# Source of the squared Q and K projections and the engine ordering around them in the RMS-norm stage of a three-block macaron kernel

A Trainium2 kernel in raw Bass, reviewed for correctness before it was run.

## The reference

~~~python
import numpy as np
import jax
import jax.numpy as jnp
def _softmax(x, axis=-1):
    return jax.nn.softmax(x, axis=axis)
def _gelu(x):
    return jax.nn.gelu(x, approximate=True)
def _silu(x):
    return jax.nn.silu(x)
def _sigmoid(x):
    return jax.nn.sigmoid(x)
def _layernorm(x, axis=-1, eps=1e-05):
    m = jnp.mean(x, axis=axis, keepdims=True)
    v = jnp.var(x, axis=axis, keepdims=True)
    return (x - m) / jnp.sqrt(v + eps)
def _scatter_add(tgt, idx, src, axis=0):
    return tgt.at[idx].add(src)
def _segment_sum(src, seg, n):
    return jax.ops.segment_sum(src, seg, n)
kernel_name = 'mk_macaron_d1_jaxref_r8_c95df2'
def setup_inputs(seed: int=0):
    np.random.seed(seed)
    _w = jnp.asarray
    def _L0_attn_setup():
        import jax, jax.numpy as jnp
        import numpy as np
        D = 128
        H = 16
        HD = D // H
        EPS = 1e-06
        def _rmsnorm(x, w):
            xf = x.astype(jnp.float32)
            var = jnp.mean(xf * xf, axis=-1, keepdims=True)
            return (w * (xf * jax.lax.rsqrt(var + EPS))).astype(x.dtype)
        key = jax.random.key(seed)
        ks = jax.random.split(key, 10)
        B, N = (2, 256)
        s = 0.02
        return {'x': jax.random.normal(ks[0], (B, N, D), jnp.float32), 'Wq': jax.random.normal(ks[1], (D, D + H), jnp.float32) * s, 'bq': jnp.zeros((D + H,), jnp.float32), 'Wk': jax.random.normal(ks[2], (D, D), jnp.float32) * s, 'bk': jnp.zeros((D,), jnp.float32), 'Wv': jax.random.normal(ks[3], (D, D), jnp.float32) * s, 'bv': jnp.zeros((D,), jnp.float32), 'Wo': jax.random.normal(ks[4], (D, D), jnp.float32) * s, 'bo': jnp.zeros((D,), jnp.float32), 'qn_w': jnp.ones((HD,), jnp.float32), 'kn_w': jnp.ones((HD,), jnp.float32)}
    _L0_attn_in = _L0_attn_setup()
    def _L0_ffn_setup():
        import jax, jax.numpy as jnp
        import numpy as np
        N_EMBD = 128
        N_STATE = 512
        key = jax.random.key(seed)
        k_x, k_w1, k_b1, k_w2, k_b2 = jax.random.split(key, 5)
        x = jax.random.normal(k_x, (4, 256, N_EMBD), dtype=jnp.float32)
        w1 = jax.random.normal(k_w1, (N_EMBD, N_STATE), dtype=jnp.float32) * (1.0 / np.sqrt(N_EMBD))
        b1 = jax.random.normal(k_b1, (N_STATE,), dtype=jnp.float32) * 0.02
        w2 = jax.random.normal(k_w2, (N_STATE, N_EMBD), dtype=jnp.float32) * (1.0 / np.sqrt(N_STATE))
        b2 = jax.random.normal(k_b2, (N_EMBD,), dtype=jnp.float32) * 0.02
        return {'x': x, 'w1': w1, 'b1': b1, 'w2': w2, 'b2': b2}
    _L0_ffn_in = _L0_ffn_setup()
    _d = {'L0_attn_x': _L0_attn_in['x'], 'L0_attn_Wq': _L0_attn_in['Wq'], 'L0_attn_bq': _L0_attn_in['bq'], 'L0_attn_Wk': _L0_attn_in['Wk'], 'L0_attn_bk': _L0_attn_in['bk'], 'L0_attn_Wv': _L0_attn_in['Wv'], 'L0_attn_bv': _L0_attn_in['bv'], 'L0_attn_Wo': _L0_attn_in['Wo'], 'L0_attn_bo': _L0_attn_in['bo'], 'L0_attn_qn_w': _L0_attn_in['qn_w'], 'L0_attn_kn_w': _L0_attn_in['kn_w'], 'L0_ffn_w1': _L0_ffn_in['w1'], 'L0_ffn_b1': _L0_ffn_in['b1'], 'L0_ffn_w2': _L0_ffn_in['w2'], 'L0_ffn_b2': _L0_ffn_in['b2']}
    _x0 = _d['L0_attn_x']
    _d['L0_attn_x'] = jax.random.normal(jax.random.fold_in(jax.random.key(seed), 1), (2, 1024, 128), dtype=_x0.dtype)
    del _x0
    return _d
def reference(L0_attn_x, L0_attn_Wq, L0_attn_bq, L0_attn_Wk, L0_attn_bk, L0_attn_Wv, L0_attn_bv, L0_attn_Wo, L0_attn_bo, L0_attn_qn_w, L0_attn_kn_w, L0_ffn_w1, L0_ffn_b1, L0_ffn_w2, L0_ffn_b2):
    def _L0_attn_ref(x, Wq, bq, Wk, bk, Wv, bv, Wo, bo, qn_w, kn_w):
        import jax, jax.numpy as jnp
        import numpy as np
        D = 128
        H = 16
        HD = D // H
        EPS = 1e-06
        def _rmsnorm(x, w):
            xf = x.astype(jnp.float32)
            var = jnp.mean(xf * xf, axis=-1, keepdims=True)
            return (w * (xf * jax.lax.rsqrt(var + EPS))).astype(x.dtype)
        B, N, _ = x.shape
        qg = x @ Wq + bq
        Q, gate = (qg[..., :D], qg[..., D:])
        K = x @ Wk + bk
        V = x @ Wv + bv
        Q = Q.reshape(B, N, H, HD).transpose(0, 2, 1, 3)
        K = K.reshape(B, N, H, HD).transpose(0, 2, 1, 3)
        V = V.reshape(B, N, H, HD).transpose(0, 2, 1, 3)
        Q = _rmsnorm(Q, qn_w)
        K = _rmsnorm(K, kn_w)
        scores = jnp.einsum('bhqd,bhkd->bhqk', Q, K) / jnp.sqrt(jnp.float32(HD))
        attn = jax.nn.softmax(scores.astype(jnp.float32), axis=-1).astype(Q.dtype)
        out = jnp.einsum('bhqk,bhkd->bhqd', attn, V)
        out = out.transpose(0, 2, 1, 3)
        out = out * jax.nn.sigmoid(gate)[..., None]
        out = out.reshape(B, N, D)
        return out @ Wo + bo
    def _L0_ffn_ref(x, w1, b1, w2, b2):
        import jax, jax.numpy as jnp
        import numpy as np
        N_EMBD = 128
        N_STATE = 512
        h = jax.nn.gelu(jnp.einsum('bse,eh->bsh', x, w1) + b1, approximate=False)
        return jnp.einsum('bsh,he->bse', h, w2) + b2
    x = L0_attn_x
    x = x + 0.5 * _L0_ffn_ref(_layernorm(x, axis=-1), L0_ffn_w1, L0_ffn_b1, L0_ffn_w2, L0_ffn_b2)
    x = x + _L0_attn_ref(_layernorm(x, axis=-1), L0_attn_Wq, L0_attn_bq, L0_attn_Wk, L0_attn_bk, L0_attn_Wv, L0_attn_bv, L0_attn_Wo, L0_attn_bo, L0_attn_qn_w, L0_attn_kn_w)
    x = x + 0.5 * _L0_ffn_ref(_layernorm(x, axis=-1), L0_ffn_w1, L0_ffn_b1, L0_ffn_w2, L0_ffn_b2)
    return x
_drawn_inputs = setup_inputs
def setup_inputs(seed=0):
    import zlib
    import numpy as np
    out = dict(_drawn_inputs(seed))
    spreads = {'L0_attn_bq': (0.0, 0.8),
     'L0_attn_bk': (0.0, 0.8),
     'L0_attn_bv': (0.0, 0.8),
     'L0_attn_bo': (0.0, 0.1),
     'L0_attn_qn_w': (1.0, 0.6),
     'L0_attn_kn_w': (1.0, 0.6)}
    factors = {'L0_attn_Wq': 8.0,
     'L0_attn_Wk': 8.0,
     'L0_attn_Wv': 8.0,
     'L0_attn_Wo': 5.772,
     'L0_ffn_b1': 5.068,
     'L0_ffn_b2': 3.329}
    for name, (base, spread) in spreads.items():
        noise = np.random.default_rng([zlib.crc32(name.encode()), seed]).standard_normal(out[name].shape)
        drawn = base * np.exp(spread * noise) if base else spread * noise
        out[name] = jnp.asarray(drawn.astype(out[name].dtype))
    for name, factor in factors.items():
        out[name] = (out[name] * factor).astype(out[name].dtype)
    return out
~~~

## The kernel before

This version failed with a data race:

~~~text
PsumBankConflict: PSUM bank conflict (core 0): Activation READ(ps) and the earlier DVE READ(ps) both use PSUM bank 6, partitions 0-31, and nothing orders them: the earlier instruction is DVE instruction #104 and engine Activation is only synchronized with DVE instructions through #103. Two engines may not access one 2048-byte PSUM bank within the same 32-partition quadrant at the same time, reads included and whether or not their bytes overlap (here partitions 0-127 on DVE and 0-127 on Activation): the bank is one single-ported RAM per partition and the hardware does not arbitrate. On trn2 the NEFF runs to completion and NRT reports TRAINIUM_NC_ERROR_TYPE_PSUM_COLLISION (NRT_EXEC_COMPLETED_WITH_ERR, code 1004), a colliding read can return corrupted data and a colliding Activation or DVE write is mostly dropped; measured for every pairing of a PE write, an Activation read or write and a DVE read or write in one block, clean across quadrants and across banks. Order the two with a semaphore wait, or put them on different banks. (neuron-cc's scheduler fences such pairs, in a pass concourse does not run; Tile serializes the accesses to each PSUM bank.)
[cut]
~~~

~~~python
from contextlib import ExitStack
import numpy as np
import concourse.bass as bass
from concourse import mybir
F32 = mybir.dt.float32
BF16 = mybir.dt.bfloat16
I32 = mybir.dt.int32
U32 = mybir.dt.uint32
ALU = mybir.AluOpType
ACT = mybir.ActivationFunctionType
AX_X = mybir.AxisListType.X
LN_EPS = 1e-5
RMS_EPS = 1e-6
SHIFT_SAFE = 30.0
def macaron_kernel(nc, x, Wq, bq, Wk, bk, Wv, bv, Wo, bo, qn_w, kn_w, w1, b1, w2, b2, out):
    P = 128
    B, N, D = x.shape
    H = Wq.shape[1] - D
    HD = D // H
    F = w1.shape[1]
    T = B * N // P
    C = B * N // 512
    TC = T // C
    M = F // P
    assert (P, D, HD, TC, T, M) == (128, 128, 8, 4, 16, 4)
    HG = 4
    G = B * H // HG
    GB = G // B
    KT = N // P
    VW = HD + 1
    PAIRS = G // 2
    PROD = 9 * HD
    SH = 96
    ROWS = SH + 6
    STEPS = 2 * KT
    TILES = 2 * STEPS
    BT = 2 * TILES
    SBUF_OF = [0, 1, 2] * ((BT - 4) // 3) + [0, 1, 0, 2]
    PREV = [max([m for m in range(-BT, n) if SBUF_OF[m % BT] == SBUF_OF[n]]) for n in range(BT)]
    FREE3 = 3
    FREE2 = 2
    RB, QR = 0, 1
    ACC = 6
    LOADS = 13
    with ExitStack() as ctx:
        def sb(name, shape, dt=F32):
            return ctx.enter_context(nc.sbuf_tensor(name, shape, dt))
        def sem(name):
            return ctx.enter_context(nc.semaphore(name))
        ps = ctx.enter_context(nc.psum_tensor("ps", [P, 8, 512], F32))
        w1_sb = sb("w1_sb", [P, F])
        w2_sb = sb("w2_sb", [P, M, D])
        wq_sb = sb("wq_sb", [P, D + H])
        wk_sb = sb("wk_sb", [P, D])
        wv_sb = sb("wv_sb", [P, D])
        wo_sb = sb("wo_sb", [P, D])
        vec_rows = sb("vec_rows", [M + 4, P])
        vec_cols = sb("vec_cols", [P, M + 4])
        b1_col = vec_cols[:, 0:M]
        bq_col, bk_col, qn_col, kn_col = (vec_cols[:, M + n:M + n + 1] for n in range(4))
        qs_col = sb("qs_col", [P, 1])
        b2_row = sb("b2_row", [P, D])
        b2h_row = sb("b2h_row", [P, D])
        bo_row = sb("bo_row", [P, D])
        bv_row = sb("bv_row", [P, D])
        bg_row = sb("bg_row", [P, H])
        qn_row = sb("qn_row", [P, HD])
        kn_row = sb("kn_row", [P, HD])
        ident = sb("ident", [P, P])
        head_mean = sb("head_mean", [P, P])
        eps = sb("eps", [P, 2])
        x_in = sb("x_in", [P, T, D])
        x_b = sb("x_b", [P, T, D])
        x_1 = sb("x_1", [P, T, D])
        x_2 = sb("x_2", [P, T, D])
        y_out = x_in
        x_n = sb("x_n", [P, T, D])
        stats = sb("stats", [P, T, 6])
        mean_var = sb("mean_var", [P, T, 2])
        ln_var = sb("ln_var", [P, T])
        rstd = sb("rstd", [P, T])
        x_nT = sb("x_nT", [P, T * P])
        oT = x_nT
        hT = sb("hT", [P, 2, M, 512])
        qk_sum = sb("qk_sum", [P, 2, 512])
        qk_sq = sb("qk_sq", [P, 2, 512])
        qk_ln = sb("qk_ln", [P, 512])
        qk_r = sb("qk_r", [P, 2, 512])
        qk_n = sb("qk_n", [P, 2, 512])
        qk_rest = sb("qk_rest", [P, 2, 512])
        parts = sb("parts", [P, 2, 3, T * P], BF16)
        v_aug = sb("v_aug", [P, G, KT, HG * VW])
        gate = sb("gate", [P, T, H])
        sig = sb("sig", [P, G, KT, HG])
        r_w = sb("r_w", [P, 4, HD])
        r_col = sb("r_col", [P, 8])
        r_bf = sb("r_bf", [P, 2], BF16)
        r_rows = sb("r_rows", [P, 3, N], BF16)
        flag = sb("flag", [P, 1], I32)
        q_st = [sb(f"q_st{p}", [P, HG, N], BF16) for p in range(2)]
        k_st = [sb(f"k_st{p}", [P, HG, N], BF16) for p in range(2)]
        v_st = [sb(f"v_st{p}", [P, KT, HG * VW]) for p in range(2)]
        probs = sb("probs", [P, 4, 1024])
        acc_sb = sb("acc_sb", [P, 2, 512])
        r_den = sb("r_den", [P, 4, HG])
        fac = sb("fac", [P, 4, HG])
        o_nat = sb("o_nat", [P, T, D])
        mx = sb("mx", [P, HG * KT])
        mx_n = sb("mx_n", [HG * KT, P])
        mx_r = sb("mx_r", [HG * KT, P])
        mx_parts = sb("mx_parts", [HG * KT, 3, P], BF16)
        m_zero = sb("m_zero", [P, N], BF16)
        part_dram = [nc.dram_tensor(f"part_dram{s}", [B, H, 3, HD, N], BF16, kind="Internal").ap() for s in range(2)]
        m_dram = nc.dram_tensor("m_dram", [G, 3, HG * N], BF16, kind="Internal").ap()
        x_loaded = [sem(f"x_loaded{c}") for c in range(C)]
        w1_loaded = sem("w1_loaded")
        w2_loaded = sem("w2_loaded")
        vec_loaded = sem("vec_loaded")
        vec_psum = sem("vec_psum")
        vec_ready = sem("vec_ready")
        attn_w_loaded = sem("attn_w_loaded")
        rows_loaded = sem("rows_loaded")
        r_w_loaded = sem("r_w_loaded")
        wo_loaded = sem("wo_loaded")
        const_step = sem("const_step")
        consts_ready = sem("consts_ready")
        xb_ready = sem("xb_ready")
        xb2_ready = sem("xb2_ready")
        xb3_ready = sem("xb3_ready")
        stats_ready = [sem(f"stats_ready{k}") for k in range(3)]
        rstd_ready = [sem(f"rstd_ready{k}") for k in range(3)]
        xn_ready = [sem(f"xn_ready{k}") for k in range(3)]
        xnT_psum = [sem(f"xnT_psum{k}") for k in range(3)]
        xnT_ready = [sem(f"xnT_ready{k}") for k in range(3)]
        h_psum = [sem(f"h_psum{k}") for k in range(2)]
        h_ready = [sem(f"h_ready{k}") for k in range(2)]
        y_psum = [sem(f"y_psum{k}") for k in range(2)]
        y_used = [sem(f"y_used{k}") for k in range(2)]
        dve_step = sem("dve_step")
        act_step = sem("act_step")
        qk_psum = sem("qk_psum")
        v_psum = sem("v_psum")
        v_used = sem("v_used")
        gate_psum = sem("gate_psum")
        gate_sum = sem("gate_sum")
        gate_exp = sem("gate_exp")
        sig_ready = sem("sig_ready")
        sq_ready = sem("sq_ready")
        sum_ready = sem("sum_ready")
        ms_psum = sem("ms_psum")
        ln_done = sem("ln_done")
        r_ready = sem("r_ready")
        norm_ready = sem("norm_ready")
        parts_ready = sem("parts_ready")
        ones_ready = sem("ones_ready")
        r_known = sem("r_known")
        r_rows_ready = sem("r_rows_ready")
        stacks_clear = sem("stacks_clear")
        parts_stored = sem("parts_stored")
        m_stored = sem("m_stored")
        shift_rows_loaded = sem("shift_rows_loaded")
        ex_loaded = sem("ex_loaded")
        ex_scores = sem("ex_scores")
        ex_max = sem("ex_max")
        ex_mT = sem("ex_mT")
        ex_step = sem("ex_step")
        ex_parts = sem("ex_parts")
        ex_stored = sem("ex_stored")
        stack_loaded = [sem(f"stack_loaded{p}") for p in range(2)]
        stack_used = [sem(f"stack_used{p}") for p in range(2)]
        v_staged = [sem(f"v_staged{p}") for p in range(2)]
        v_st_used = [sem(f"v_st_used{p}") for p in range(2)]
        scores_ready = sem("scores_ready")
        probs_ready = sem("probs_ready")
        pv_done = sem("pv_done")
        acc_copied = sem("acc_copied")
        accT_psum = sem("accT_psum")
        norm_step = sem("norm_step")
        o_ready = sem("o_ready")
        oT_psum = sem("oT_psum")
        oT_ready = sem("oT_ready")
        o_psum = sem("o_psum")
        o_used = sem("o_used")
        out_ready = sem("out_ready")
        out_stored = sem("out_stored")
        x_dram = x.rearrange("b (t p) d -> p (b t) d", p=P)
        out_dram = out.rearrange("b (t p) d -> p (b t) d", p=P)
        def chunk(c):
            return slice(c * TC, (c + 1) * TC)
        def cols(c):
            return slice(c * 512, (c + 1) * 512)
        RSTD_GROUPS = [[[0], [1], [2], [3]], [[0, 1, 2], [3]], [[0], [1, 2, 3]]]
        def rstd_group(stage, c):
            return next(n for n, g in enumerate(RSTD_GROUPS[stage]) if c in g)
        def per_head(w):
            return bass.AP(w.tensor, w.offset, [[0, 1], [0, H], [1, HD]])
        block = ctx.enter_context(nc.Block())
        @block.sync
        def _(sp):
            for c in range(C):
                sp.dma_start(x_in[:, chunk(c), :], x_dram[:, chunk(c), :]).then_inc(x_loaded[c], 16)
                if c == 0:
                    sp.dma_start(w1_sb[:], w1).then_inc(w1_loaded, 16)
                    sp.dma_start(vec_rows[0:M, :], b1.rearrange("(m p) -> m p", p=P)).then_inc(vec_loaded, 16)
                    sp.dma_start(vec_rows[M:M + 1, :], bq[0:D].unsqueeze(0)).then_inc(vec_loaded, 16)
                    sp.dma_start(vec_rows[M + 1:M + 2, :], bk.unsqueeze(0)).then_inc(vec_loaded, 16)
                    sp.dma_start(vec_rows[M + 2:M + 3, :].rearrange("o (h d) -> o h d", d=HD),
                                 per_head(qn_w)).then_inc(vec_loaded, 16)
                    sp.dma_start(vec_rows[M + 3:M + 4, :].rearrange("o (h d) -> o h d", d=HD),
                                 per_head(kn_w)).then_inc(vec_loaded, 16)
            sp.dma_start(w2_sb[:], w2.rearrange("(m p) e -> p m e", p=P)).then_inc(w2_loaded, 16)
            for b in range(B):
                for s in range(2):
                    sp.wait_ge(parts_ready, 2 * (2 * b + 2))
                    for part in range(3):
                        sp.dma_start(part_dram[s][b, :, part], parts[:, s, part, b * N:(b + 1) * N]
                                     ).then_inc(parts_stored, 16)
            sp.wait_ge(stacks_clear, 1)
            sp.dma_start(m_dram.rearrange("g s (j n) -> (g s j) n", j=HG), m_zero[0:G * 3 * HG, :]).then_inc(m_stored, 16)
            sp.wait_ge(r_rows_ready, 1)
            for p in range(2):
                for j in range(HG):
                    sp.dma_start(q_st[p][SH:SH + 3, j, :], r_rows[0:1, :, :]).then_inc(shift_rows_loaded, 16)
            sp.wait_ge(parts_stored, 16 * 6 * B)
            sp.wait_ge(m_stored, 16)
            sp.wait_ge(shift_rows_loaded, 16 * 2 * HG)
            def load_group(g, p, done):
                q, k = (part_dram[s].rearrange("b (g j) s d t -> (b g) s d j t", j=HG) for s in range(2))
                for i in range(3):
                    for n in range(3):
                        rows = slice(HD * (3 * i + n), HD * (3 * i + n + 1))
                        sp.dma_start(q_st[p][rows, :, :], q[bass.ds(g, 1), i].rearrange("g d j t -> (g d) j t")
                                     ).then_inc(done, 16)
                    rows = slice(3 * HD * i, 3 * HD * (i + 1))
                    sp.dma_start(k_st[p][rows, :, :], k[bass.ds(g, 1)].rearrange("g s d j t -> (g s d) j t")
                                 ).then_inc(done, 16)
                sp.dma_start(q_st[p][SH + 3:SH + 6, :, :].rearrange("s j t -> s (j t)"),
                             m_dram[bass.ds(g, 1)].rearrange("g s n -> (g s) n")).then_inc(done, 16)
            sp.wait_ge(r_known, 1)
            large = sp.value_load(flag[0:1, 0:1], min_val=0, max_val=1)
            with sp.If(large > 0):
                with sp.Fori(0, G) as g:
                    sp.wait_ge(ex_scores, g * (HG * KT))
                    load_group(g, 0, ex_loaded)
                    sp.wait_ge(ex_parts, g + 1)
                    sp.dma_start(m_dram[bass.ds(g, 1)].rearrange("g s (u n) -> (g u) s n", u=HG * KT),
                                 mx_parts[:]).then_inc(ex_stored, 16)
                sp.wait_ge(ex_stored, 16 * G)
            with sp.Fori(0, PAIRS) as i:
                for p in range(2):
                    sp.wait_ge(stack_used[p], i)
                    load_group(i * 2 + p, p, stack_loaded[p])
            for c in range(C):
                sp.wait_ge(out_ready, c + 1)
                sp.dma_start(out_dram[:, chunk(c), :], y_out[:, chunk(c), :]).then_inc(out_stored, 16)
            sp.wait_ge(out_stored, 16 * C)
        @block.gpsimd
        def _(pool):
            pool.dma_start(b2_row[:], b2.partition_broadcast(P)).then_inc(rows_loaded, 16)
            pool.dma_start(bo_row[:], bo.partition_broadcast(P)).then_inc(rows_loaded, 16)
            nc.gpsimd.memset(ident[:], 0.0).then_inc(const_step, 1)
            nc.gpsimd.memset(head_mean[:], 1.0 / HD).then_inc(const_step, 1)
            nc.gpsimd.memset(eps[:, 0:1], LN_EPS)
            nc.gpsimd.memset(eps[:, 1:2], RMS_EPS).then_inc(const_step, 1)
            pool.wait_ge(const_step, 3)
            nc.gpsimd.affine_select(out=ident[:], in_=ident[:], compare_op=ALU.not_equal, fill=1.0, base=0,
                                    pattern=[[-1, P]], channel_multiplier=1).then_inc(consts_ready, 1)
            hm = head_mean[:].rearrange("p (h d) -> p h d", d=HD)
            nc.gpsimd.affine_select(out=hm, in_=hm, compare_op=ALU.is_ge, fill=0.0, base=0,
                                    pattern=[[-HD, H], [0, HD]], channel_multiplier=1).then_inc(const_step, 1)
            pool.wait_ge(const_step, 4)
            nc.gpsimd.affine_select(out=hm, in_=hm, compare_op=ALU.is_ge, fill=0.0, base=HD - 1,
                                    pattern=[[HD, H], [0, HD]], channel_multiplier=-1).then_inc(consts_ready, 1)
            pool.wait_ge(rows_loaded, 32)
            nc.gpsimd.tensor_scalar(b2h_row[:], b2_row[:], 0.5, None, ALU.mult).then_inc(const_step, 1)
            pool.wait_ge(const_step, 5)
            for c in range(C):
                pool.wait_ge(x_loaded[c], 16)
                nc.gpsimd.tensor_tensor(x_b[:, chunk(c), :], x_in[:, chunk(c), :],
                                        b2h_row[:].unsqueeze(1).to_broadcast([P, TC, D]), ALU.add).then_inc(xb_ready, 1)
            nc.gpsimd.memset(v_aug[:], 1.0).then_inc(ones_ready, 1)
            for p in range(2):
                nc.gpsimd.memset(q_st[p][:].bitcast(U32), 0)
                nc.gpsimd.memset(k_st[p][:].bitcast(U32), 0)
            nc.gpsimd.memset(m_zero[:].bitcast(U32), 0).then_inc(const_step, 1)
            pool.wait_ge(const_step, 6)
            for p in range(2):
                last = nc.gpsimd.memset(k_st[p][SH:ROWS, :, :], 1.0)
            last.then_inc(stacks_clear, 1)
            pool.wait_ge(stacks_clear, 1)
            for c in range(C):
                pool.wait_ge(y_used[0], c + 1)
                nc.gpsimd.tensor_tensor(x_b[:, chunk(c), :], x_1[:, chunk(c), :],
                                        bo_row[:].unsqueeze(1).to_broadcast([P, TC, D]), ALU.add).then_inc(xb2_ready, 1)
            pool.wait_ge(v_used, C)
            with pool.Fori(0, PAIRS) as i:
                for p in range(2):
                    pool.wait_ge(v_st_used[p], i)
                    nc.gpsimd.tensor_copy(v_st[p][:], v_aug[:, bass.ds(i * 2 + p, 1)].rearrange("p g k v -> p (g k) v")
                                          ).then_inc(v_staged[p], 1)
            for c in range(C):
                pool.wait_ge(o_used, c + 1)
                nc.gpsimd.tensor_tensor(x_b[:, chunk(c), :], x_2[:, chunk(c), :],
                                        b2h_row[:].unsqueeze(1).to_broadcast([P, TC, D]), ALU.add).then_inc(xb3_ready, 1)
        @block.scalar
        def _(act):
            count = [0]
            def done(ins):
                count[0] += 1
                ins.then_inc(act_step, 1)
                act.wait_ge(act_step, count[0])
            act.dma_start(wq_sb[:], Wq).then_inc(attn_w_loaded, 16)
            act.dma_start(wk_sb[:], Wk).then_inc(attn_w_loaded, 16)
            act.dma_start(wv_sb[:], Wv).then_inc(attn_w_loaded, 16)
            act.dma_start(bv_row[:], bv.partition_broadcast(P)).then_inc(attn_w_loaded, 16)
            act.dma_start(bg_row[:], bq[D:D + H].partition_broadcast(P)).then_inc(attn_w_loaded, 16)
            act.dma_start(qn_row[:], qn_w.partition_broadcast(P)).then_inc(r_w_loaded, 16)
            act.dma_start(kn_row[:], kn_w.partition_broadcast(P)).then_inc(r_w_loaded, 16)
            act.dma_start(wo_sb[:], Wo).then_inc(wo_loaded, 16)
            def inverse_std(stage, group):
                t = slice(group[0] * TC, (group[-1] + 1) * TC)
                act.wait_ge(stats_ready[stage], group[-1] + 1)
                done(nc.scalar.activation(ln_var[:, t], mean_var[:, t, 1], ACT.Ln, bias=eps[:, 0:1]))
                nc.scalar.activation(rstd[:, t], ln_var[:, t], ACT.Exp, scale=-0.5).then_inc(rstd_ready[stage], 1)
            def copy_xnT(stage, c):
                act.wait_ge(xnT_psum[stage], c + 1)
                nc.scalar.copy(x_nT[:, cols(c)], ps[:, 4, :]).then_inc(xnT_ready[stage], 1)
            def gelu(f, c):
                if c >= 2:
                    act.wait_ge(y_psum[f], c - 1)
                for m in range(M):
                    act.wait_ge(h_psum[f], M * c + m + 1)
                    nc.scalar.activation(hT[:, c % 2, m, :], ps[:, m, :], ACT.Gelu,
                                         bias=b1_col[:, m:m + 1]).then_inc(h_ready[f], 1)
            act.wait_ge(consts_ready, 2)
            for g in RSTD_GROUPS[0]:
                inverse_std(0, g)
            act.wait_ge(vec_ready, 1)
            copy_xnT(0, 0)
            for c in range(C):
                if c + 1 < C:
                    copy_xnT(0, c + 1)
                gelu(0, c)
            for g in RSTD_GROUPS[1]:
                inverse_std(1, g)
            act.wait_ge(attn_w_loaded, 16 * 5)
            copy_xnT(1, 0)
            for c in range(C):
                for s, b_col in ((0, bq_col), (1, bk_col)):
                    act.wait_ge(qk_psum, 2 * c + s + 1)
                    nc.scalar.activation(qk_sq[:, s, :], ps[:, 6 + s, :], ACT.Square,
                                         bias=b_col[:, 0:1]).then_inc(sq_ready, 1)
                if c + 1 < C:
                    copy_xnT(1, c + 1)
                for s in range(2):
                    act.wait_ge(ms_psum, 2 * c + s + 1)
                    ins = nc.scalar.activation(qk_ln[:], ps[:, 6 + s, :], ACT.Ln, bias=eps[:, 1:2])
                    ins.then_inc(ln_done, 1)
                    act.wait_ge(ln_done, 2 * c + s + 1)
                    if c >= 1:
                        act.wait_ge(norm_ready, 2 * c - 1 + s)
                    nc.scalar.activation(qk_r[:, s, :], qk_ln[:], ACT.Exp, scale=-0.5).then_inc(r_ready, 1)
            act.wait_ge(gate_sum, 1)
            nc.scalar.activation(gate[:], gate[:], ACT.Exp, scale=-1.0).then_inc(gate_exp, 1)
            act.wait_ge(v_used, C)
            act.wait_ge(gate_sum, 1)
            act.sem_inc(probs_ready, FREE3)
            def exp_tiles(i, first, last):
                for n in range(first, last):
                    act.wait_ge(scores_ready, i * BT + n + 1)
                    act.wait_ge(pv_done, i * (BT // 2) + n // 2 - 1 + FREE2)
                    b = SBUF_OF[n]
                    nc.scalar.activation(probs[:, n % 4, :], ps[:, 2 * b:2 * b + 2, :].rearrange("p b n -> p (b n)"),
                                         ACT.Exp).then_inc(probs_ready, 1)
            with act.Fori(0, PAIRS) as i:
                exp_tiles(i, 0, BT)
            def copy_oT(c):
                act.wait_ge(oT_psum, c + 1)
                nc.scalar.copy(oT[:, cols(c)], ps[:, 4, :]).then_inc(oT_ready, 1)
            for c in range(C):
                copy_oT(c)
            for g in RSTD_GROUPS[2]:
                inverse_std(2, g)
            copy_xnT(2, 0)
            for c in range(C):
                if c + 1 < C:
                    copy_xnT(2, c + 1)
                gelu(1, c)
        @block.vector
        def _(dve):
            count = [0]
            def done(ins):
                count[0] += 1
                ins.then_inc(dve_step, 1)
                dve.wait_ge(dve_step, count[0])
            def token_stats(stage, src, c):
                for t in range(c * TC, (c + 1) * TC):
                    last = nc.vector.bn_stats(stats[:, t, :], src[:, t, :])
                done(last)
                for t in range(c * TC, (c + 1) * TC):
                    last = nc.vector.bn_aggr(mean_var[:, t, :], stats[:, t, :])
                last.then_inc(stats_ready[stage], 1)
            def normalise(stage, src, c):
                dve.wait_ge(rstd_ready[stage], rstd_group(stage, c) + 1)
                dve.wait_ge(stats_ready[stage], c + 1)
                for t in range(c * TC, (c + 1) * TC):
                    last = nc.vector.tensor_scalar(x_n[:, t, :], src[:, t, :], mean_var[:, t, 0:1], rstd[:, t:t + 1],
                                                   ALU.subtract, ALU.mult)
                last.then_inc(xn_ready[stage], 1)
            for c in range(C):
                if c == 1:
                    dve.wait_ge(vec_psum, 1)
                    nc.vector.tensor_copy(vec_cols[:], ps[:, 7, 0:M + 4]).then_inc(vec_ready, 1)
                dve.wait_ge(x_loaded[c], 16)
                token_stats(0, x_in, c)
                if c >= 1:
                    normalise(0, x_in, c - 1)
            normalise(0, x_in, C - 1)
            dve.wait_ge(r_w_loaded, 16 * 2)
            dve.wait_ge(vec_ready, 1)
            done(nc.vector.tensor_scalar(qs_col[:], qn_col, float(HD) ** -0.5, None, ALU.mult))
            done(nc.vector.tensor_tensor(r_w[:, 0, :], qn_row[:], kn_row[:], ALU.mult))
            done(nc.vector.tensor_scalar(r_w[:, 1, :], r_w[:, 0, :], -1.0, None, ALU.mult))
            done(nc.vector.tensor_tensor(r_w[:, 2, :], r_w[:, 0, :], r_w[:, 1, :], ALU.max))
            done(nc.vector.reduce_max(r_col[:, 0:1], r_w[:, 2, :], AX_X))
            done(nc.vector.tensor_scalar(r_col[:, 1:2], r_col[:, 0:1], -float(HD) ** 0.5, None, ALU.mult))
            nc.vector.tensor_scalar(flag[:], r_col[:, 1:2], -SHIFT_SAFE, None, ALU.is_lt).then_inc(r_known, 1)
            done(nc.vector.tensor_copy(r_bf[:, 0:1], r_col[:, 1:2]))
            done(nc.vector.tensor_tensor(r_col[:, 2:3], r_col[:, 1:2], r_bf[:, 0:1], ALU.subtract))
            done(nc.vector.tensor_copy(r_bf[:, 1:2], r_col[:, 2:3]))
            done(nc.vector.tensor_tensor(r_col[:, 3:4], r_col[:, 2:3], r_bf[:, 1:2], ALU.subtract))
            for s, part in enumerate((r_bf[0:1, 0:1], r_bf[0:1, 1:2], r_col[0:1, 3:4])):
                last = nc.vector.tensor_copy(r_rows[0:1, s, :], part.to_broadcast([1, N]))
            last.then_inc(r_rows_ready, 1)
            for c in range(C):
                dve.wait_ge(xb_ready, c + 1)
                dve.wait_ge(y_psum[0], c + 1)
                ins = nc.vector.scalar_tensor_tensor(
                    out=x_1[:, chunk(c), :].rearrange("p t d -> p (t d)"), in0=ps[:, 5, :], scalar=0.5,
                    in1=x_b[:, chunk(c), :].rearrange("p t d -> p (t d)"), op0=ALU.mult, op1=ALU.add)
                ins.then_inc(y_used[0], 1)
                dve.wait_ge(y_used[0], c + 1)
                token_stats(1, x_1, c)
            normalise(1, x_1, 0)
            dve.wait_ge(attn_w_loaded, 16 * 5)
            dve.wait_ge(ones_ready, 1)
            for c in range(C):
                for s, b_col in ((0, bq_col), (1, bk_col)):
                    dve.wait_ge(qk_psum, 2 * c + s + 1)
                    nc.vector.tensor_scalar(qk_sum[:, s, :], ps[:, 6 + s, :], b_col[:, 0:1], None,
                                            ALU.add).then_inc(sum_ready, 1)
                if c + 1 < C:
                    normalise(1, x_1, c + 1)
                dve.wait_ge(v_psum, c + 1)
                for tl in range(TC):
                    b, kt = divmod(c * TC + tl, KT)
                    last = nc.vector.tensor_tensor(
                        v_aug[:, b * GB:(b + 1) * GB, kt, :].rearrange("p g (j v) -> p g j v", v=VW)[:, :, :, 0:HD],
                        ps[:, 5, tl * D:(tl + 1) * D].rearrange("p (g j d) -> p g j d", j=HG, d=HD),
                        bv_row[:].rearrange("p (g j d) -> p g j d", j=HG, d=HD), ALU.add)
                last.then_inc(v_used, 1)
                for s, w_col in ((0, qs_col), (1, kn_col)):
                    dve.wait_ge(r_ready, 2 * c + s + 1)
                    nc.vector.scalar_tensor_tensor(out=qk_n[:, s, :], in0=qk_sum[:, s, :], scalar=w_col[:, 0:1],
                                                   in1=qk_r[:, s, :], op0=ALU.mult, op1=ALU.mult
                                                   ).then_inc(norm_ready, 1)
                    dve.wait_ge(norm_ready, 2 * c + s + 1)
                    done(nc.vector.tensor_copy(parts[:, s, 0, cols(c)], qk_n[:, s, :]))
                    done(nc.vector.tensor_tensor(qk_rest[:, s, :], qk_n[:, s, :], parts[:, s, 0, cols(c)],
                                                 ALU.subtract))
                    done(nc.vector.tensor_copy(parts[:, s, 1, cols(c)], qk_rest[:, s, :]))
                    nc.vector.tensor_tensor(parts[:, s, 2, cols(c)], qk_rest[:, s, :], parts[:, s, 1, cols(c)],
                                            ALU.subtract).then_inc(parts_ready, 1)
            dve.wait_ge(gate_psum, 1)
            nc.vector.tensor_tensor(gate[:], ps[:, 0, 0:T * H].rearrange("p (t h) -> p t h", h=H),
                                    bg_row[:].unsqueeze(1).to_broadcast([P, T, H]), ALU.add).then_inc(gate_sum, 1)
            dve.wait_ge(gate_exp, 1)
            done(nc.vector.tensor_scalar(gate[:], gate[:], 1.0, None, ALU.add))
            for b in range(B):
                last = nc.vector.reciprocal(
                    sig[:, b * GB:(b + 1) * GB, :, :],
                    gate[:, b * KT:(b + 1) * KT, :].rearrange("p t (g j) -> p g t j", j=HG))
            last.then_inc(sig_ready, 1)
            dve.wait_ge(r_known, 1)
            large = dve.value_load(flag[0:1, 0:1], min_val=0, max_val=1)
            U = HG * KT
            with dve.If(large > 0):
                with dve.Fori(0, G) as g:
                    for u in range(U):
                        dve.wait_ge(ex_scores, g * U + u + 1)
                        nc.vector.reduce_max(mx[:, u:u + 1], ps[:, 2 * (u % 2):2 * (u % 2) + 2, :]
                                             .rearrange("p b n -> p (b n)"), AX_X).then_inc(ex_max, 1)
                    dve.wait_ge(ex_mT, g + 1)
                    nc.vector.tensor_scalar(mx_n[:], ps[0:U, 4, 0:P], -1.0, None, ALU.mult).then_inc(ex_step, 1)
                    dve.wait_ge(ex_step, g * 4 + 1)
                    dve.wait_ge(ex_stored, g * 16)
                    nc.vector.tensor_copy(mx_parts[:, 0, :], mx_n[:]).then_inc(ex_step, 1)
                    dve.wait_ge(ex_step, g * 4 + 2)
                    nc.vector.tensor_tensor(mx_r[:], mx_n[:], mx_parts[:, 0, :], ALU.subtract).then_inc(ex_step, 1)
                    dve.wait_ge(ex_step, g * 4 + 3)
                    nc.vector.tensor_copy(mx_parts[:, 1, :], mx_r[:]).then_inc(ex_step, 1)
                    dve.wait_ge(ex_step, g * 4 + 4)
                    nc.vector.tensor_tensor(mx_parts[:, 2, :], mx_r[:], mx_parts[:, 1, :],
                                            ALU.subtract).then_inc(ex_parts, 1)
            dve.wait_ge(sig_ready, 1)
            dve.sem_inc(o_ready, FREE2)
            def finish(b, i, k):
                half = k % 2
                bank = ACC + half
                item = (b * (GB // 2) + i) * 4 + k
                g = b * GB + i * 2 + k // 2
                heads = bass.ds((i * 2 + k // 2) * (HG * HD), HG * HD)
                dve.wait_ge(pv_done, item * KT + KT + FREE2)
                nc.vector.tensor_copy(acc_sb[:, half, :], ps[:, bank, :]).then_inc(acc_copied, 1)
                dve.wait_ge(accT_psum, item + 1)
                rows = ps[:, bank, :].rearrange("p (t j v) -> p t j v", j=HG, v=32)
                nc.vector.reciprocal(r_den[:], rows[:, :, :, HD]).then_inc(norm_step, 1)
                dve.wait_ge(norm_step, item * 2 + 1)
                nc.vector.tensor_tensor(fac[:], r_den[:], sig[:, bass.ds(g, 1), 4 * half:4 * half + 4, :]
                                        .rearrange("p g t j -> p (g t) j"), ALU.mult).then_inc(norm_step, 1)
                dve.wait_ge(norm_step, item * 2 + 2)
                nc.vector.tensor_tensor(
                    o_nat[:, bass.ds(b * KT + 4 * half, 4), heads].rearrange("p t (j d) -> p t j d", d=HD),
                    rows[:, :, :, 0:HD], fac[:].unsqueeze(3).to_broadcast([P, 4, HG, HD]),
                    ALU.mult).then_inc(o_ready, 1)
            with dve.Fori(0, B) as b:
                with dve.Fori(0, GB // 2) as i:
                    for k in range(4):
                        finish(b, i, k)
            for c in range(C):
                dve.wait_ge(xb2_ready, c + 1)
                dve.wait_ge(o_psum, c + 1)
                nc.vector.tensor_tensor(x_2[:, chunk(c), :].rearrange("p t d -> p (t d)"), ps[:, 5, :],
                                        x_b[:, chunk(c), :].rearrange("p t d -> p (t d)"), ALU.add).then_inc(o_used, 1)
                dve.wait_ge(o_used, c + 1)
                token_stats(2, x_2, c)
            for c in range(C):
                normalise(2, x_2, c)
            for c in range(C):
                dve.wait_ge(xb3_ready, c + 1)
                dve.wait_ge(y_psum[1], c + 1)
                nc.vector.scalar_tensor_tensor(
                    out=y_out[:, chunk(c), :].rearrange("p t d -> p (t d)"), in0=ps[:, 5, :], scalar=0.5,
                    in1=x_b[:, chunk(c), :].rearrange("p t d -> p (t d)"), op0=ALU.mult, op1=ALU.add
                ).then_inc(out_ready, 1)
        @block.tensor
        def _(pe):
            def transpose_xn(stage, c):
                pe.wait_ge(xn_ready[stage], c + 1)
                if c >= 1:
                    pe.wait_ge(xnT_ready[stage], c)
                for tl in range(TC):
                    last = nc.tensor.transpose(ps[:, 4, tl * P:(tl + 1) * P], x_n[:, c * TC + tl, :], ident[:])
                last.then_inc(xnT_psum[stage], 1)
            def ffn_in(f, stage, c):
                pe.wait_ge(xnT_ready[stage], c + 1)
                for m in range(M):
                    if c >= 1:
                        pe.wait_ge(h_ready[f], M * (c - 1) + m + 1)
                    nc.tensor.matmul(ps[:, m, :], w1_sb[:, m * P:(m + 1) * P], x_nT[:, cols(c)],
                                     start=True, stop=True).then_inc(h_psum[f], 1)
            def ffn_out(f, c, used):
                pe.wait_ge(h_ready[f], M * (c + 1))
                if c >= 1:
                    pe.wait_ge(used, c)
                for tl in range(TC):
                    for m in range(M):
                        last = nc.tensor.matmul(ps[:, 5, tl * D:(tl + 1) * D], hT[:, c % 2, m, tl * P:(tl + 1) * P],
                                                w2_sb[:, m, :], start=(m == 0), stop=(m == M - 1))
                last.then_inc(y_psum[f], 1)
            def ffn(f, stage, used):
                transpose_xn(stage, 0)
                ffn_in(f, stage, 0)
                for c in range(1, C):
                    transpose_xn(stage, c)
                    ffn_in(f, stage, c)
                    ffn_out(f, c - 1, used)
                ffn_out(f, C - 1, used)
            pe.wait_ge(consts_ready, 1)
            pe.wait_ge(vec_loaded, 16 * 5)
            nc.tensor.transpose(ps[:, 7, 0:M + 4], vec_rows[:], ident[0:M + 4, 0:M + 4]).then_inc(vec_psum, 1)
            pe.wait_ge(consts_ready, 2)
            pe.wait_ge(w1_loaded, 16)
            pe.wait_ge(w2_loaded, 16)
            ffn(0, 0, y_used[0])
            pe.wait_ge(attn_w_loaded, 16 * 5)
            pe.wait_ge(y_used[0], C)
            transpose_xn(1, 0)
            for c in range(C):
                pe.wait_ge(xnT_ready[1], c + 1)
                for s, w in ((0, wq_sb[:, 0:D]), (1, wk_sb[:])):
                    if c >= 1:
                        pe.wait_ge(ln_done, 2 * c - 1 + s)
                    nc.tensor.matmul(ps[:, 6 + s, :], w, x_nT[:, cols(c)], start=True, stop=True).then_inc(qk_psum, 1)
                if c >= 1:
                    pe.wait_ge(v_used, c)
                for tl in range(TC):
                    t = c * TC + tl
                    nc.tensor.matmul(ps[:, 0, t * H:(t + 1) * H], x_nT[:, t * P:(t + 1) * P], wq_sb[:, D:D + H],
                                     start=True, stop=True)
                    last = nc.tensor.matmul(ps[:, 5, tl * D:(tl + 1) * D], x_nT[:, t * P:(t + 1) * P], wv_sb[:],
                                            start=True, stop=True)
                last.then_inc(v_psum, 1)
                if c + 1 < C:
                    transpose_xn(1, c + 1)
                for s in range(2):
                    pe.wait_ge(sq_ready, 2 * c + s + 1)
                    pe.wait_ge(sum_ready, 2 * c + s + 1)
                    last = nc.tensor.matmul(ps[:, 6 + s, :], head_mean[:], qk_sq[:, s, :], start=True, stop=True)
                    last.then_inc(ms_psum, 1)
                if c == C - 1:
                    pe.wait_ge(ms_psum, 2 * C)
                    pe.sem_inc(gate_psum, 1)
            pe.wait_ge(v_used, C)
            pe.wait_ge(gate_sum, 1)
            pe.wait_ge(xnT_ready[1], C)
            pe.wait_ge(r_known, 1)
            large = pe.value_load(flag[0:1, 0:1], min_val=0, max_val=1)
            U = HG * KT
            with pe.If(large > 0):
                pe.sem_inc(ex_max, 2)
                with pe.Fori(0, G) as g:
                    pe.wait_ge(ex_loaded, g * (16 * LOADS) + 16 * LOADS)
                    for u in range(U):
                        j, qt = divmod(u, KT)
                        pe.wait_ge(ex_max, g * U + u + 1)
                        for h in range(2):
                            last = nc.tensor.matmul(ps[:, 2 * (u % 2) + h, :], q_st[0][0:ROWS, j, qt * P:(qt + 1) * P],
                                                    k_st[0][0:ROWS, j, h * 512:(h + 1) * 512], start=True, stop=True)
                        last.then_inc(ex_scores, 1)
                    pe.wait_ge(ex_max, g * U + U + 2)
                    nc.tensor.transpose(ps[0:U, 4, 0:P], mx[:], ident[:]).then_inc(ex_mT, 1)
                pe.wait_ge(ex_parts, G)
            pe.sem_inc(pv_done, FREE2)
            def scores(i, n, wait=True):
                p, m = divmod(n % BT, TILES)
                step, jj = divmod(m, 2)
                half, kt = divmod(step, KT)
                if m == 0:
                    pe.wait_ge(stack_loaded[p], (i + n // BT) * (16 * LOADS) + 16 * LOADS)
                pe.wait_ge(probs_ready, i * BT + (n - n % BT) + PREV[n % BT] + 1 + FREE3)
                for u in range(2):
                    j = 2 * jj + u
                    last = nc.tensor.matmul(ps[:, 2 * SBUF_OF[n % BT] + u, :],
                                            k_st[p][0:ROWS, j, kt * P:(kt + 1) * P],
                                            q_st[p][0:ROWS, j, half * 512:(half + 1) * 512], start=True, stop=True)
                last.then_inc(scores_ready, 1)
                if m == TILES - 1:
                    pe.wait_ge(scores_ready, i * BT + n + 1)
                    pe.sem_inc(stack_used[p], 1)
            def weighted(i, s):
                p, step = divmod(s, STEPS)
                half, kt = divmod(step, KT)
                if step == 0:
                    pe.wait_ge(v_staged[p], i + 1)
                if kt == 0:
                    pe.wait_ge(o_ready, i * 4 + 2 * p + half + 1)
                pe.wait_ge(probs_ready, i * BT + 2 * s + 2 + FREE3)
                for j in range(HG):
                    last = nc.tensor.matmul(ps[32 * j:32 * j + VW, ACC + half, :],
                                            v_st[p][:, kt, j * VW:(j + 1) * VW],
                                            probs[:, (2 * s + j // 2) % 4, (j % 2) * 512:(j % 2 + 1) * 512],
                                            start=(kt == 0), stop=(kt == KT - 1))
                last.then_inc(pv_done, 1)
            def turn(i, k):
                half = k % 2
                pe.wait_ge(acc_copied, i * 4 + k + 1)
                for t in range(4):
                    last = nc.tensor.transpose(ps[:, ACC + half, t * P:(t + 1) * P],
                                               acc_sb[:, half, t * P:(t + 1) * P], ident[:])
                last.then_inc(accT_psum, 1)
            def iteration(i, final):
                for s in range(2 * STEPS):
                    more = not (final and s == 2 * STEPS - 1)
                    if more:
                        scores(i, 2 * s + 2)
                    weighted(i, s)
                    if s == STEPS - 1 or s == 2 * STEPS - 1:
                        pe.wait_ge(pv_done, i * (2 * STEPS) + s + 1 + FREE2)
                        pe.sem_inc(v_st_used[s // STEPS], 1)
                    if more:
                        scores(i, 2 * s + 3)
                    if s % KT == 1 and s > KT:
                        turn(i, s // KT - 1)
                turn(i, 3)
            scores(0, 0)
            scores(0, 1)
            with pe.Fori(0, PAIRS - 1) as i:
                iteration(i, False)
            iteration(PAIRS - 1, True)
            pe.wait_ge(wo_loaded, 16)
            pe.wait_ge(o_ready, 2 * G + FREE2)
            for c in range(C):
                if c >= 1:
                    pe.wait_ge(oT_ready, c)
                for tl in range(TC):
                    last = nc.tensor.transpose(ps[:, 4, tl * P:(tl + 1) * P], o_nat[:, c * TC + tl, :], ident[:])
                last.then_inc(oT_psum, 1)
                pe.wait_ge(oT_ready, c + 1)
                if c >= 1:
                    pe.wait_ge(o_used, c)
                for tl in range(TC):
                    t = c * TC + tl
                    last = nc.tensor.matmul(ps[:, 5, tl * D:(tl + 1) * D], oT[:, t * P:(t + 1) * P], wo_sb[:],
                                            start=True, stop=True)
                last.then_inc(o_psum, 1)
            pe.wait_ge(o_used, C)
            ffn(1, 2, out_ready)
_INS = ["L0_attn_x", "L0_attn_Wq", "L0_attn_bq", "L0_attn_Wk", "L0_attn_bk", "L0_attn_Wv", "L0_attn_bv",
        "L0_attn_Wo", "L0_attn_bo", "L0_attn_qn_w", "L0_attn_kn_w", "L0_ffn_w1", "L0_ffn_b1", "L0_ffn_w2",
        "L0_ffn_b2"]
_OUTS = [((2, 1024, 128), "float32")]
def kernel(**inputs):
    import numpy as _np
    import concourse.bacc as _bacc
    from concourse import mybir as _mybir
    from concourse.bass_utils import run_bass_kernel_spmd as _run
    nc = _bacc.Bacc("TRN2", target_bir_lowering=False, num_devices=1)
    arrays, args = {}, []
    for name in _INS:
        a = _np.ascontiguousarray(inputs[name])
        arrays[f"in_{name}"] = a
        args.append(nc.dram_tensor(f"in_{name}", a.shape, _mybir.dt.from_np(a.dtype), kind="ExternalInput").ap())
    for i, (shape, dtype) in enumerate(_OUTS):
        dt = _mybir.dt.from_np(_np.dtype(dtype))
        args.append(nc.dram_tensor(f"out_{i}", shape, dt, kind="ExternalOutput").ap())
    macaron_kernel(nc, *args)
    r = _run(nc, [arrays], core_ids=[0])
    got = tuple(r.results[0][f"out_{i}"] for i in range(len(_OUTS)))
    return got[0]
~~~

## The change

The Q and K projections land in PSUM banks 6 and 7, and the kernel needs both their biased values and the squares of those for the per-head RMS norm. VectorE now evacuates each bank once into `qk_sum` with the bias added. ScalarE squares that SBUF copy instead of reading the same PSUM bank itself. The semaphores follow this chain: `sum_ready` gates the square, `sq_ready` gates both the mean-square matmul and the next overwrite of `qk_sum`.

~~~diff
--- before.py
+++ after.py
@@ -345,12 +345,11 @@
                 inverse_std(1, g)
             act.wait_ge(attn_w_loaded, 16 * 5)
             copy_xnT(1, 0)
             for c in range(C):
-                for s, b_col in ((0, bq_col), (1, bk_col)):
-                    act.wait_ge(qk_psum, 2 * c + s + 1)
-                    nc.scalar.activation(qk_sq[:, s, :], ps[:, 6 + s, :], ACT.Square,
-                                         bias=b_col[:, 0:1]).then_inc(sq_ready, 1)
+                for s in range(2):
+                    act.wait_ge(sum_ready, 2 * c + s + 1)
+                    nc.scalar.activation(qk_sq[:, s, :], qk_sum[:, s, :], ACT.Square).then_inc(sq_ready, 1)
                 if c + 1 < C:
                     copy_xnT(1, c + 1)
                 for s in range(2):
                     act.wait_ge(ms_psum, 2 * c + s + 1)
@@ -446,8 +445,10 @@
             dve.wait_ge(ones_ready, 1)
             for c in range(C):
                 for s, b_col in ((0, bq_col), (1, bk_col)):
                     dve.wait_ge(qk_psum, 2 * c + s + 1)
+                    if c >= 1:
+                        dve.wait_ge(sq_ready, 2 * c - 1 + s)
                     nc.vector.tensor_scalar(qk_sum[:, s, :], ps[:, 6 + s, :], b_col[:, 0:1], None,
                                             ALU.add).then_inc(sum_ready, 1)
                 if c + 1 < C:
                     normalise(1, x_1, c + 1)
@@ -604,9 +605,8 @@
                 if c + 1 < C:
                     transpose_xn(1, c + 1)
                 for s in range(2):
                     pe.wait_ge(sq_ready, 2 * c + s + 1)
-                    pe.wait_ge(sum_ready, 2 * c + s + 1)
                     last = nc.tensor.matmul(ps[:, 6 + s, :], head_mean[:], qk_sq[:, s, :], start=True, stop=True)
                     last.then_inc(ms_psum, 1)
                 if c == C - 1:
                     pe.wait_ge(ms_psum, 2 * C)
~~~

## The check

The check is the build for the chip, then a run in the instruction-level simulator with its race detector on. The run must end, and the outputs must be finite and agree with the reference within bounds. The ways it can end:

A. it passes
B. a data race: two accesses to the same memory (SBUF, PSUM or DRAM) that nothing orders, a PSUM bank conflict among them
C. a semaphore race: a wait that different increments can meet, or an increment or clear that is not ordered with a wait and can change what the wait sees
D. deadlock or hang: instructions wait on each other for ever, whether the build finds the cycle, the simulator stops, or the run times out
E. NaN or inf turns up in an output or on the way
F. wrong values: finite, but they differ from the reference by more than the check allows
G. a read of memory that was never written or still holds another tile's data, or an access out of bounds
H. the build refuses the kernel: no space, an operand or instruction that the hardware rules do not allow, or a check of the builder such as low-precision accumulation
I. the chip stops the program with an error

## The review, before the run

**Banks 6 and 7, projection stage (most at risk).**
- For chunk c and side s, PE writes `ps[:, 6 + s, :]` and VectorE reads it after `dve.wait_ge(qk_psum, 2 * c + s + 1)`.
- ScalarE no longer touches the bank here. It reads `qk_sum` after `act.wait_ge(sum_ready, 2 * c + s + 1)`.
- PE then overwrites the bank with the `head_mean` product after only `pe.wait_ge(sq_ready, 2 * c + s + 1)`. The direct `sum_ready` wait is gone, so the order is DVE read, `sum_ready`, Square, `sq_ready`, PE. It holds by transitivity, with the same index at each link.
- ScalarE's `Ln` follows `ms_psum`. PE's next projection waits for `ln_done >= 2 * c - 1 + s`. At c = 1 that is 1 and 2, the `Ln` of chunk 0 for the same side.
- VectorE's next read follows that matmul, so the ACT and DVE reads are ordered both ways.

This dropped wait deserves the least trust. It needs a detector that joins clocks through a semaphore, which the reported "synchronized through #103" wording suggests.

**`qk_sum` and its neighbours.**
- Overwriting `qk_sum[s]` at c waits for `sq_ready >= 2 * c - 1 + s`, which is the Square of chunk c-1 on that side (1 and 2 at c = 1, 5 and 6 at c = 3).
- VectorE reads its own `qk_sum` only after `r_ready`, which descends from that write.
- `qk_sq` is rewritten after ScalarE has waited for `ms_psum` of chunk c-1.
- `qk_r` is guarded by `norm_ready`. `qk_ln` is reused in order on one engine.

**Deadlock.** VectorE computes both sums before any wait on `v_psum` or `r_ready`. ScalarE squares before `copy_xnT(1, c + 1)`. PE's transpose for c+1 needs `normalise(1, x_1, c + 1)`, which comes after the sums and needs nothing from the squares. No cycle appears. Each of `sum_ready` and `sq_ready` has one incrementing engine and reaches 8.

**Other shared banks.**
- Bank 0: the gate read is fenced by `gate_psum` and `gate_sum`.
- Bank 5: `v_used`, `o_used` and `out_ready` order VectorE against PE. Exp tiles on banks 4 and 5 follow `scores_ready`, issued after `v_used >= C`.
- Bank 4: `xnT_ready` and `oT_ready` cover reuse. The output projection starts after the last `weighted`, which needs `probs_ready` of 3 + 256.
- Banks 6 and 7 as accumulators: `o_ready` starts at 2, and item n waits for n + 1, which is item n-2 finished. `turn` waits on `acc_copied`, and VectorE then on `accT_psum`.

**Score loop counts.** BT = 64. `PREV` is -2, -3 and -1 for tiles 0, 1 and 2, giving waits of 2, 1 and 3 against the initial 3. Tile 64 waits for tile 62, which is available. Four `probs` slots match `pv_done >= n//2 + 1`, counting the initial 2. There are 13 loads per group and `LOADS = 13`. VectorE's 16 items match PE's 4 iterations of 4.

**Uninitialised data.** The copy of the accumulator bank includes partitions 32j+9 to 32j+31, which `weighted` never writes. The projection and mean-square matmuls filled all 128 partitions and 512 columns of both banks, so this is finite stale data. Only columns 0 to 8 of each 32 are used after the transpose. Accumulation groups sit in separate quadrants, so `start` in one leaves the others' bits alone.

**Numerics.** Square of `ps + b` is unchanged, with the bias now added on VectorE. The exponent shift bounds scores from above. Below the threshold of 30, exponents stay above about -60. The large-shift branch probably is not taken, since it needs a weight product above 10.6. Its waits also trace consistently, although `ex_max` is incremented by two engines there.

**Build.** The new activation has an SBUF source, an SBUF destination and no bias. The kernel already uses activations without a bias, for example `gate[:], gate[:], ACT.Exp`.

Chances: A 0.83, B 0.06, C 0.02, D 0.02, E 0.01, F 0.03, G 0.01, H 0.01, I 0.01.

Forecast: A

## The result

The version failed with a data race.

~~~text
RaceCondition: Single-core race (core 0)
WRITE(qk_ln) without proper synchronization with prior op READ(qk_ln) which is Activation instruction #46, but this WRITE is only synchronized with Activation instructions through #45.
Prior Instruction I-401 : ACT Activation wait:S[ln_done]>=1 out=[dt.float32@qk_r_set:[[1024, 128], [1, 512]]] in=[dt.float32@qk_ln_set:[[512, 128], [1, 512]], 0, -0.5, 0] func=ActivationFunctionType.Exp  update:S[r_ready]++1
Current Instruction I-403 : ACT Activation wait:S[ms_psum]>=2 out=[dt.float32@qk_ln_set:[[512, 128], [1, 512]]] in=[dt.float32@ps_set+3584:[[4096, 128], [1, 512]], dt.float32@eps_set+1:[[2, 128], [1, 1]], 1, 0] func=ActivationFunctionType.Ln  update:S[ln_done]++1
~~~

## The repair

A later version passed the same check. Against the failing version:

~~~diff
--- before.py
+++ after.py
@@ -84,7 +84,7 @@
         hT = sb("hT", [P, 2, M, 512])
         qk_sum = sb("qk_sum", [P, 2, 512])
         qk_sq = sb("qk_sq", [P, 2, 512])
-        qk_ln = sb("qk_ln", [P, 512])
+        qk_ln = sb("qk_ln", [P, 2, 512])
         qk_r = sb("qk_r", [P, 2, 512])
         qk_n = sb("qk_n", [P, 2, 512])
         qk_rest = sb("qk_rest", [P, 2, 512])
@@ -353,12 +353,14 @@
                     copy_xnT(1, c + 1)
                 for s in range(2):
                     act.wait_ge(ms_psum, 2 * c + s + 1)
-                    ins = nc.scalar.activation(qk_ln[:], ps[:, 6 + s, :], ACT.Ln, bias=eps[:, 1:2])
+                    if c >= 1:
+                        act.wait_ge(r_ready, 2 * c - 1 + s)
+                    ins = nc.scalar.activation(qk_ln[:, s, :], ps[:, 6 + s, :], ACT.Ln, bias=eps[:, 1:2])
                     ins.then_inc(ln_done, 1)
                     act.wait_ge(ln_done, 2 * c + s + 1)
                     if c >= 1:
                         act.wait_ge(norm_ready, 2 * c - 1 + s)
-                    nc.scalar.activation(qk_r[:, s, :], qk_ln[:], ACT.Exp, scale=-0.5).then_inc(r_ready, 1)
+                    nc.scalar.activation(qk_r[:, s, :], qk_ln[:, s, :], ACT.Exp, scale=-0.5).then_inc(r_ready, 1)
             act.wait_ge(gate_sum, 1)
             nc.scalar.activation(gate[:], gate[:], ACT.Exp, scale=-1.0).then_inc(gate_exp, 1)
             act.wait_ge(v_used, C)
~~~

## Which parts matter

Each of these was run through the same check:

- only the part of the repair at lines 87 to 87 (from `qk_ln = sb("qk_ln", [P, 512])`) of the failing version: was refused by the build ("AssertionError: activation free size mismatch: AP[0] has 1024 elements per partition, AP[1] has 512 elements per partition /   line 727, in kernel: macaron_kernel(nc, *args) /   line 305, in macaron_kernel: @block.scalar")
- only the part of the repair at lines 356 to 356 (from `ins = nc.scalar.activation(qk_ln[:], ps[:, 6 + s, :], ACT.Ln, bias=eps`) of the failing version: was refused by the build ("IndexError: too many indices for AP: access pattern is 2-dimensional, but 3 were indexed /   line 729, in kernel: macaron_kernel(nc, *args) /   line 305, in macaron_kernel: @block.scalar")
- only the part of the repair at lines 361 to 361 (from `nc.scalar.activation(qk_r[:, s, :], qk_ln[:], ACT.Exp, scale=-0.5).the`) of the failing version: was refused by the build ("IndexError: too many indices for AP: access pattern is 2-dimensional, but 3 were indexed /   line 727, in kernel: macaron_kernel(nc, *args) /   line 305, in macaron_kernel: @block.scalar")
- the repair without its part at lines 87 to 87 (from `qk_ln = sb("qk_ln", [P, 512])`) of the failing version: was refused by the build ("IndexError: too many indices for AP: access pattern is 2-dimensional, but 3 were indexed /   line 729, in kernel: macaron_kernel(nc, *args) /   line 305, in macaron_kernel: @block.scalar")
- the repair without its part at lines 356 to 356 (from `ins = nc.scalar.activation(qk_ln[:], ps[:, 6 + s, :], ACT.Ln, bias=eps`) of the failing version: was refused by the build ("AssertionError: activation free size mismatch: AP[0] has 1024 elements per partition, AP[1] has 512 elements per partition /   line 727, in kernel: macaron_kernel(nc, *args) /   line 305, in macaron_kernel: @block.scalar")
- the repair without its part at lines 361 to 361 (from `nc.scalar.activation(qk_r[:, s, :], qk_ln[:], ACT.Exp, scale=-0.5).the`) of the failing version: was refused by the build ("AssertionError: activation free size mismatch: AP[0] has 512 elements per partition, AP[1] has 1024 elements per partition /   line 729, in kernel: macaron_kernel(nc, *args) /   line 305, in macaron_kernel: @block.scalar")

## Why

**The fault.** In the RMS-norm stage, ScalarE keeps the logarithm of the mean square in one buffer, `qk_ln = sb("qk_ln", [P, 512])`. Both sides s = 0 and s = 1 of a chunk use it. For each side the code runs:

- `act.wait_ge(ms_psum, 2 * c + s + 1)`
- `ins = nc.scalar.activation(qk_ln[:], ps[:, 6 + s, :], ACT.Ln, bias=eps[:, 1:2])`
- `act.wait_ge(ln_done, 2 * c + s + 1)`
- `nc.scalar.activation(qk_r[:, s, :], qk_ln[:], ACT.Exp, scale=-0.5).then_inc(r_ready, 1)`

The `ln_done` wait orders each `Exp` after its own `Ln`. Within a chunk, nothing orders the s = 1 `Ln` after the s = 0 `Exp`. This is a write-after-read on one engine.

**The trip in the message.** The prior instruction waits for `S[ln_done]>=1`. Since 2c + s + 1 = 1, it is the `Exp` of c = 0, s = 0. The current one waits for `S[ms_psum]>=2` and reads `ps_set+3584`. That is 7 × 512, bank 7, so it is the `Ln` of c = 0, s = 1.

That `Ln` overwrites `qk_ln` with no proof that the `Exp` has read it. The second `ms_psum` increment descends from the second `sq_ready`, a `Square` issued before either `Ln`. The `Exp` signals only `r_ready`, and no line of the scalar block waits on it. "Synchronized … through #45" with the `Exp` as #46 fits: the `ln_done` wait covers the `Ln` just before the `Exp` and nothing later.

**Other trips.** The same pair is unordered in all four chunks. At c ≥ 1 the wait `norm_ready, 2 * c - 1 + s` stands after the `Ln` and refers to chunk c-1.

From s = 1 of one chunk to s = 0 of the next there is an order. VectorE waits for `r_ready` ≥ 2c before computing the sums of chunk c, and ScalarE waits for `sum_ready, 2 * c + s + 1` before squaring them.

**Relation to the change.** The diff changes none of the `Ln` and `Exp` lines. The earlier version stopped first at the bank 6 conflict; with that gone, the run reached this older fault. The later version passed with the changed squares and without the dropped `sum_ready` wait in the PE block, so the change itself was sound.

**The repair.** `qk_ln` becomes `[P, 2, 512]`, and the `Ln` and `Exp` each use `qk_ln[:, s, :]`. The s = 1 `Ln` then writes other bytes than the s = 0 `Exp` reads. This cures the conflict rather than hiding it.

The added `act.wait_ge(r_ready, 2 * c - 1 + s)` orders `Ln` (c, s) after `Exp` (c-1, s), which is increment 2(c-1) + s + 1. By the chain above that order already followed from `sum_ready`, so the line looks redundant, though explicit.

**What the runs settle.** All six partial runs were refused by the build, for mismatched shapes or too many indices. They show only that the allocation and the two indexings must change together. None separates the split buffer from the `r_ready` wait, which shares a part with the `Ln` indexing. The split without the wait is not run.

A smaller repair would keep one buffer and put `act.wait_ge(r_ready, 2 * c + s)` before the `Ln` (not run). It waits for the immediately preceding `Exp`, at the price of a stall between the sides.

## On a chip

Nothing shown settles harm on a chip. The Trainium skill's "ScalarE: Activation LUTs" measures that back-to-back activations overlap by about 93 ns, which does not show that this `Ln` starts before the `Exp` has ended. Whether its first write could pass the last reads of the `Exp` in the engine's in-order queue is not measured in anything shown.

## The review in hindsight

The step that went wrong is "`qk_ln` is reused in order on one engine." It assumed that issue order on ScalarE also orders a write after an earlier read, and it named no semaphore.

The code argued against that. Between the `Ln` and the `Exp`, both on ScalarE, stands `act.wait_ge(ln_done, 2 * c + s + 1)`, and the `done` helper waits in the same way after an instruction of its own engine. The reverse edge, from the s = 0 `Exp` to the s = 1 `Ln`, would need a wait on `r_ready` or on a semaphore that descends from it, or an explicit drain; no wait before that `Ln` covers this `Exp`. Setting c = 0 and s = 1 shows it: the `Ln` itself waits only for `ms_psum` ≥ 2, and that chain goes back to a `Square` issued before the first `Exp`.

The review traced `qk_sum` through its semaphores with numbers, but passed this buffer in one clause.

Its least-trusted place, the dropped `sum_ready` wait, was sound: the passing version leaves it dropped. The tracing of banks 6 and 7 also held.

## What to carry to other kernels

Treat a scratch buffer reused by one engine like a buffer shared between engines: for each overwrite, name the wait (or, for a reader on the same engine, the explicit drain) that proves the previous reader has finished. A wait between producer and consumer orders only that direction; the next write needs its own edge or a separate buffer half, and each later reuse of a half needs an edge again. When a change removes the first reported race, trace the unchanged instructions after it too, since the earlier stop kept them from being checked.
